# First edge pass: distances split into three bf16 parts and broadcast to all partitions by a TensorE matmul, with the PSUM window banks rearranged

A Trainium2 kernel in raw Bass, reviewed for correctness before it was run.

## The reference

~~~python
import numpy as np
import jax
import jax.numpy as jnp
def _softmax(x, axis=-1):
    return jax.nn.softmax(x, axis=axis)
def _gelu(x):
    return jax.nn.gelu(x, approximate=True)
def _silu(x):
    return jax.nn.silu(x)
def _sigmoid(x):
    return jax.nn.sigmoid(x)
def _layernorm(x, axis=-1, eps=1e-05):
    m = jnp.mean(x, axis=axis, keepdims=True)
    v = jnp.var(x, axis=axis, keepdims=True)
    return (x - m) / jnp.sqrt(v + eps)
def _scatter_add(tgt, idx, src, axis=0):
    return tgt.at[idx].add(src)
def _segment_sum(src, seg, n):
    return jax.ops.segment_sum(src, seg, n)
kernel_name = 'mk_gnn_preln_d2_gnn_r8_683596'
def setup_inputs(seed: int=0):
    np.random.seed(seed)
    _w = jnp.asarray
    def _rec_inputs():
        import jax
        import jax.numpy as jnp
        _gk = jax.random.key(seed)
        x = -0.0003713 + 1 * jax.random.normal(jax.random.fold_in(_gk, 1), (12500, 128), jnp.float32)
        _s = jax.random.randint(jax.random.fold_in(_gk, 2), (100000,), 0, 12500, jnp.int32)
        _d = jax.random.randint(jax.random.fold_in(_gk, 3), (100000,), 0, 12500, jnp.int32)
        _loop = jnp.arange(12500, dtype=jnp.int32)
        src = jnp.concatenate([_s, _d, _loop])
        dst = jnp.concatenate([_d, _s, _loop])
        _o = jnp.argsort(dst, stable=True)
        src = src[_o]
        dst = dst[_o]
        edge_attr_128 = 9.41057e-06 + 1 * jax.random.normal(jax.random.fold_in(_gk, 12), (212500, 128), jnp.float32)
        edge_weight = jax.random.uniform(jax.random.fold_in(_gk, 14), (212500,), jnp.float32, 0.0, 0.999998)
        return (x, src, dst, edge_attr_128, edge_weight)
    x, src, dst, edge_attr_128, edge_weight = _rec_inputs()
    def _L0_gnn_setup():
        import jax, jax.numpy as jnp
        import numpy as np
        N = 12500
        E = 200000
        D = 128
        key = jax.random.key(seed)
        ks = jax.random.split(key, 8)
        x = jax.random.normal(ks[0], (N, D), dtype=jnp.float32)
        edge_index = jax.random.randint(ks[1], (2, E), 0, N, dtype=jnp.int32)
        edge_attr = jax.random.normal(ks[2], (E, D), dtype=jnp.float32)
        eps = jnp.zeros((), dtype=jnp.float32)
        s = 1.0 / np.sqrt(D)
        W1 = jax.random.uniform(ks[3], (D, D), jnp.float32, -s, s)
        b1 = jax.random.uniform(ks[4], (D,), jnp.float32, -s, s)
        W2 = jax.random.uniform(ks[5], (D, D), jnp.float32, -s, s)
        b2 = jax.random.uniform(ks[6], (D,), jnp.float32, -s, s)
        return {'x': x, 'edge_index': edge_index, 'edge_attr': edge_attr, 'eps': eps, 'W1': W1, 'b1': b1, 'W2': W2, 'b2': b2}
    _L0_gnn_all = _L0_gnn_setup()
    _L0_gnn_in = {k: v for k, v in _L0_gnn_all.items() if k in ('eps', 'W1', 'b1', 'W2', 'b2')}
    del _L0_gnn_all
    def _L1_gnn_setup():
        import jax, jax.numpy as jnp
        import numpy as np
        N_NODES = 3750
        DEGREE = 16
        N_EDGES = N_NODES * DEGREE
        F = 128
        F_OUT = 128
        ONSET = 0.8
        CUTOFF = 1.0
        def _ssp(x):
            return jax.nn.softplus(x) - jnp.log(2.0).astype(x.dtype)
        def _smooth_cutoff(d):
            t = (d - ONSET) / (CUTOFF - ONSET)
            ramp = 0.5 * (jnp.cos(jnp.float32(np.pi) * t) + 1.0)
            return jnp.where(d < ONSET, 1.0, jnp.where(d > CUTOFF, 0.0, ramp))
        key = jax.random.key(seed)
        ks = jax.random.split(key, 10)
        h = jax.random.normal(ks[0], (N_NODES, F), dtype=jnp.float32)
        edge_feat = jax.random.normal(ks[1], (N_EDGES, F), dtype=jnp.float32)
        dist = jax.random.uniform(ks[2], (N_EDGES,), dtype=jnp.float32)
        src = jax.random.randint(ks[3], (N_EDGES,), 0, N_NODES, dtype=jnp.int32)
        dst = jnp.repeat(jnp.arange(N_NODES, dtype=jnp.int32), DEGREE)
        s = 1.0 / np.sqrt(F)
        W1 = jax.random.normal(ks[4], (F, F), dtype=jnp.float32) * s
        b1 = jnp.zeros((F,), dtype=jnp.float32)
        W2 = jax.random.normal(ks[5], (F, F), dtype=jnp.float32) * s
        b2 = jnp.zeros((F,), dtype=jnp.float32)
        W3 = jax.random.normal(ks[6], (F, F_OUT), dtype=jnp.float32) * s
        b3 = jnp.zeros((F_OUT,), dtype=jnp.float32)
        return {'h': h, 'edge_feat': edge_feat, 'dist': dist, 'src': src, 'dst': dst, 'W1': W1, 'b1': b1, 'W2': W2, 'b2': b2, 'W3': W3, 'b3': b3}
    _L1_gnn_all = _L1_gnn_setup()
    _L1_gnn_in = {k: v for k, v in _L1_gnn_all.items() if k in ('W1', 'b1', 'W2', 'b2', 'W3', 'b3')}
    del _L1_gnn_all
    return {'x': x, 'src': src, 'dst': dst, 'edge_attr_128': edge_attr_128, 'edge_weight': edge_weight, 'L0_gnn_eps': _L0_gnn_in['eps'], 'L0_gnn_W1': _L0_gnn_in['W1'], 'L0_gnn_b1': _L0_gnn_in['b1'], 'L0_gnn_W2': _L0_gnn_in['W2'], 'L0_gnn_b2': _L0_gnn_in['b2'], 'L1_gnn_W1': _L1_gnn_in['W1'], 'L1_gnn_b1': _L1_gnn_in['b1'], 'L1_gnn_W2': _L1_gnn_in['W2'], 'L1_gnn_b2': _L1_gnn_in['b2'], 'L1_gnn_W3': _L1_gnn_in['W3'], 'L1_gnn_b3': _L1_gnn_in['b3']}
def reference(x, src, dst, edge_attr_128, edge_weight, L0_gnn_eps, L0_gnn_W1, L0_gnn_b1, L0_gnn_W2, L0_gnn_b2, L1_gnn_W1, L1_gnn_b1, L1_gnn_W2, L1_gnn_b2, L1_gnn_W3, L1_gnn_b3):
    import jax
    import jax.numpy as jnp
    def _L0_gnn_ref(x, edge_index, edge_attr, eps, W1, b1, W2, b2):
        import jax, jax.numpy as jnp
        import numpy as np
        N = 12500
        E = 200000
        D = 128
        src = edge_index[0]
        dst = edge_index[1]
        msg = jax.nn.relu(x[src] + edge_attr)
        aggr = jax.ops.segment_sum(msg, dst, num_segments=N)
        z = (1.0 + eps) * x + aggr
        h = jax.nn.relu(z @ W1 + b1)
        return h @ W2 + b2
    def _L1_gnn_ref(h, edge_feat, dist, src, dst, W1, b1, W2, b2, W3, b3):
        import jax, jax.numpy as jnp
        import numpy as np
        N_NODES = 3750
        DEGREE = 16
        N_EDGES = N_NODES * DEGREE
        F = 128
        F_OUT = 128
        ONSET = 0.8
        CUTOFF = 1.0
        def _ssp(x):
            return jax.nn.softplus(x) - jnp.log(2.0).astype(x.dtype)
        def _smooth_cutoff(d):
            t = (d - ONSET) / (CUTOFF - ONSET)
            ramp = 0.5 * (jnp.cos(jnp.float32(np.pi) * t) + 1.0)
            return jnp.where(d < ONSET, 1.0, jnp.where(d > CUTOFF, 0.0, ramp))
        N, Fdim = h.shape
        gamma = jnp.float32(Fdim)
        muk = jnp.linspace(0.0, 1.0, Fdim, dtype=jnp.float32)
        bf = jnp.exp(-gamma * (dist[:, None] - muk) ** 2)
        bf = _ssp(bf @ W1 + b1)
        bf = _ssp(bf @ W2 + b2)
        cut = _smooth_cutoff(dist)[:, None]
        msg = h[src] * edge_feat * bf * cut
        node_h = jax.ops.segment_prod(msg, dst, num_segments=N)
        return _ssp(node_h @ W3 + b3)
    edge_index = jnp.stack([src, dst])
    h = jnp.maximum(_layernorm(x, axis=-1), 0.0)
    x = x + _L0_gnn_ref(h, edge_index, edge_attr_128, L0_gnn_eps, L0_gnn_W1, L0_gnn_b1, L0_gnn_W2, L0_gnn_b2)
    h = jnp.maximum(_layernorm(x, axis=-1), 0.0)
    x = x + _L1_gnn_ref(h, edge_attr_128, edge_weight, src, dst, L1_gnn_W1, L1_gnn_b1, L1_gnn_W2, L1_gnn_b2, L1_gnn_W3, L1_gnn_b3)
    return x
_drawn_inputs = setup_inputs
def setup_inputs(seed=0):
    import zlib
    import numpy as np
    out = dict(_drawn_inputs(seed))
    spreads = {'L1_gnn_b1': (0.0, 0.8), 'L1_gnn_b2': (0.0, 0.8), 'L1_gnn_b3': (0.0, 0.523)}
    factors = {'edge_weight': 8.0,
     'L0_gnn_b1': 8.0,
     'L0_gnn_b2': 3.525,
     'L1_gnn_W1': 8.0,
     'L1_gnn_W2': 8.0,
     'L1_gnn_W3': 8.0}
    for name, (base, spread) in spreads.items():
        noise = np.random.default_rng([zlib.crc32(name.encode()), seed]).standard_normal(out[name].shape)
        drawn = base * np.exp(spread * noise) if base else spread * noise
        out[name] = jnp.asarray(drawn.astype(out[name].dtype))
    for name, factor in factors.items():
        out[name] = (out[name] * factor).astype(out[name].dtype)
    return out
~~~

## The kernel before

This version passed the check below.

Parts that the change does not touch are left out, as marked.

~~~python
from contextlib import ExitStack
import numpy as np
import concourse.bass as bass
from concourse import mybir
F32 = mybir.dt.float32
BF16 = mybir.dt.bfloat16
I32 = mybir.dt.int32
ALU = mybir.AluOpType
ACT = mybir.ActivationFunctionType
AX_X = mybir.AxisListType.X
P = 128
T = 4
B = P * T
UNROLL = 4
LN2 = float(np.log(2.0))
LN_EPS = 1e-5
EXP_CAP = 2.0 ** 60
Z_CAP = 40.0
GAMMA = 128.0
ONSET, CUTOFF = 0.8, 1.0
EXP_LN_TABLES = 6
def fills(b, slot, ring, per):
    return per // ring * (b - slot) + per
def wait(engine, semaphore, count):
    if not isinstance(count, int) or count > 0:
        engine.wait_ge(semaphore, count)
def landed(n, slot, ring, per=16):
    return per * len(range(slot, n, ring))
def pipeline(engine, n, tail, step):
    head, whole = 2 * UNROLL, n - n % UNROLL
    for s in range(min(head, whole)):
        step(s, s % UNROLL)
    if head < whole:
        with engine.Fori(head // UNROLL, whole // UNROLL) as turn:
            for u in range(UNROLL):
                step(turn * UNROLL + u, u)
    for s in range(whole, n + tail):
        step(s, s % UNROLL)
def program(nc, x_rows, x_cols, src_t, dst_t, prev_t, next_t, dst_rows, base, dist_t, dist_rows,
            edge, mu, ident_in, iota_in, eps, W01, b01, W02, b02, W11, b11, W12, b12, W13, b13, out):
    NG = x_rows.shape[0]
    NB = edge.shape[0]
    NN = NG * B
    AW = NN + P + 1
    NC = NB * T
    CH = NC // T
    assert NB % UNROLL == 0 and CH <= B
    h0_dram = nc.dram_tensor("h0", (NN, P), F32, kind="Internal").ap()
    h1_dram = nc.dram_tensor("h1", (NN, P), F32, kind="Internal").ap()
    x1_dram = nc.dram_tensor("x1_cols", (NG, P, B), F32, kind="Internal").ap()
    filt_dram = nc.dram_tensor("filtered_edges", (NB, P, B), F32, kind="Internal").ap()
    with ExitStack() as ctx:
        def sb(name, shape, dt=F32):
            return ctx.enter_context(nc.sbuf_tensor(name, shape, dt))
        def sem(name):
            return ctx.enter_context(nc.semaphore(name))
        def sems(name, n):
            return [sem(f"{name}{i}") for i in range(n)]
        bank = [ctx.enter_context(nc.psum_tensor(f"bank{i}", [P, B], F32)) for i in range(8)]
        ident = sb("ident", [P, P])
        iota = sb("iota", [P, B])
        ones = sb("ones", [P, P])
        ones_bf = sb("ones_bf", [P, P], BF16)
        neg_mu = sb("neg_mu", [P, 1])
        one_eps = sb("one_eps", [P, 1])
        half_pi = sb("half_pi", [P, 1])
        ln_eps = sb("ln_eps", [P, 1])
        w01, w02, w11, w12, w13 = (sb(n, [P, P]) for n in ("w01", "w02", "w11", "w12", "w13"))
        c01, c02, c11, c12, c13 = (sb(n, [P, 1]) for n in ("c01", "c02", "c11", "c12", "c13"))
        c11m, c12m, c13m = (sb(n, [P, 1]) for n in ("c11m", "c12m", "c13m"))
        place = sb("place", [P, NB, T])
        end_place = sb("end_place", [P, NB, T])
        cut_start = sb("cut_start", [P, NC])
        cut_rest = sb("cut_rest", [P, NC])
        code = sb("code", [1, NB], I32)
        acc = sb("acc", [P, AW])
        ga = [sb(f"gathered{i}", [P, B]) for i in range(4)]
        eb = [sb(f"edges{i}", [P, B]) for i in range(4)]
        mb = [sb(f"message{i}", [P, B]) for i in range(2)]
        hot = [sb(f"hot{i}", [P, B]) for i in range(2)]
        db = [sb(f"dist{i}", [P, B]) for i in range(2)]
        bf = [sb(f"basis{i}", [P, B]) for i in range(2)]
        pair = [sb(f"logs{i}", [P, 2 * B]) for i in range(2)]
        y1, y2 = [t[:, 0:B] for t in pair], [t[:, B:2 * B] for t in pair]
        a1 = [sb(f"hidden{i}", [P, B]) for i in range(2)]
        fo = [sb(f"filtered{i}", [P, B]) for i in range(2)]
        rest_rows, start_rows = mb, db
        rest, start = bf + y1, a1 + y2
        group = y1 + y2
        scan, scan_rows = fo, [sb(f"scan_rows{i}", [P, B]) for i in range(2)]
        win = [sb(f"window{i}", [P, P]) for i in range(2)]
        idx = [sb(f"idx{i}", [P, T], I32) for i in range(4)]
        stats = [sb(f"stats{i}", [P, T, 6]) for i in range(2)]
        mv = [sb(f"mean_var{i}", [P, T, 2]) for i in range(4)]
        rstd = [sb(f"rstd{i}", [P, T]) for i in range(4)]
        newton = [sb(f"newton{i}", [P, T]) for i in range(4)]
        shift = [sb(f"shift{i}", [P, T]) for i in range(4)]
        dst_i = sb("dst_i", [P, NC], I32)
        prev_i = sb("prev_i", [P, NC], I32)
# ... lines 100 to 102 left out
        bad_n = sb("bad_n", [1, NB])
        first_in = sem("first_in")
        const_in = sem("const_in")
        ends_set = sem("ends_set")
        setup_v = sem("setup_v")
        clamped = sem("clamped")
        cos_done = sem("cos_done")
        bad_ready = sem("bad_ready")
        bad_sum = sem("bad_sum")
        bad_read = sem("bad_read")
        bias_ready = sem("bias_ready")
        codes_ready = sem("codes_ready")
        cuts_ready = sem("cuts_ready")
        xa_in, xb_in, xc_in = sems("xa_in", 4), sems("xb_in", 4), sems("xc_in", 4)
        a_mv, a_rstd, a_shift, a_norm, a_turned, a_acc, a_log, a_newton = (sem("a_" + n) for n in (
            "mv", "rstd", "shift", "norm", "turned", "acc", "log", "newton"))
        b_hid, b_relu, b_mlp, b_x1, b_turned, b_mv, b_rstd, b_shift, b_norm, b_log, b_newton = (
            sem("b_" + n) for n in (
                "hid", "relu", "mlp", "x1", "turned", "mv", "rstd", "shift", "norm", "log", "newton"))
        c_z, c_cap, c_exp, c_log, c_ssp, c_sum = (sem("c_" + n) for n in (
            "z", "cap", "exp", "log", "ssp", "sum"))
        h0_out, h1_out = (sems(n, 2) for n in ("h0_out", "h1_out"))
        x1_out, out_out = (sems(n, 4) for n in ("x1_out", "out_out"))
        acc_ones = sem("acc_ones")
        gathers_due, edge_loops = sem("gathers_due"), sem("edge_loops")
        idx0_in, e_in = sems("idx0_in", 4), sems("e_in", 4)
        dist_in, g0_in, filt_out = sems("dist_in", 2), sems("g0_in", 4), sems("filt_out", 2)
        added, hot0, relu0, turned0, win0, acc0 = (sem(n) for n in (
            "added", "hot0", "relu0", "turned0", "win0", "acc0"))
        squared, basis = sem("squared"), sem("basis")
        z1_done, z2_done, exp_pair, cap_pair, log_pair, ssp1, ssp2 = (sem(n) for n in (
            "z1_done", "z2_done", "exp_pair", "cap_pair", "log_pair", "ssp1", "ssp2"))
        e_turned, filtered = sem("e_turned"), sem("filtered")
        idx1_in, f_in, g1_in = (sems(n, 4) for n in ("idx1_in", "f_in", "g1_in"))
        masked, h_turned, start_done, rest_done, scanned = (sem(n) for n in (
            "masked", "h_turned", "start_done", "rest_done", "scanned"))
        scan_turned, scan_copied, hot1, win1, no_end, acc1 = (sem(n) for n in (
            "scan_turned", "scan_copied", "hot1", "win1", "no_end", "acc1"))
        block = ctx.enter_context(nc.Block())
        first_consts = [(ident[:], ident_in), (one_eps[:], eps)]
        consts = [
            (dist_e[:], dist_t), (iota[:], iota_in), (neg_mu[:], mu),
            (w01[:], W01), (w02[:], W02), (w11[:], W11), (w12[:], W12), (w13[:], W13),
            (c01[:], b01), (c02[:], b02), (c11[:], b11), (c12[:], b12), (c13[:], b13),
# ... lines 147 to 149 left out
        FIRST, CONSTS = 16 * len(first_consts), 16 * len(consts)
# ... lines 151 to 161 left out
        def _(sp):
            def norm_x(s, u):
                if isinstance(s, int) and s == 1:
                    for tile, dram in first_consts:
                        sp.dma_start(tile, dram).then_inc(first_in, 16)
                if live(s, 0, NG):
                    wait(sp, a_norm, s - 3)
                    sp.dma_start(ga[u][:], x_rows[bass.ds(s, 1)].rearrange("a p c -> (a p) c")).then_inc(xa_in[u], 16)
                if live(s, 3, NG):
                    j, k = s - 3, (u - 3) % 2
                    wait(sp, a_norm, j + 1)
                    sp.dma_start(h0_dram[bass.ds(j * B, B), :].rearrange("(p t) f -> p (t f)", t=T),
                                 mb[k][:]).then_inc(h0_out[k], 16)
            pipeline(sp, NG, 3, norm_x)
            def edges_0(s, u):
                if live(s, 0, NB):
                    wait(sp, g0_in[u], fills(s, u, 4, 64) - 64)
                    sp.dma_start(idx[u][:], src_t[bass.ds(s, 1)].rearrange("a p t -> (a p) t")).then_inc(idx0_in[u], 16)
                if live(s, 1, NB):
                    b, k = s - 1, (u - 1) % 2
                    wait(sp, squared, b - 1)
                    sp.dma_start(db[k][:], dist_rows[bass.ds(b, 1), :].to_broadcast([P, B])).then_inc(dist_in[k], 16)
                if live(s, 2, NB):
                    b, r = s - 2, (u - 2) % 4
                    wait(sp, added, b - 3)
                    wait(sp, e_turned, b - 3)
                    sp.dma_start(eb[r][:], edge[bass.ds(b, 1)].rearrange("a p c -> (a p) c")).then_inc(e_in[r], 16)
                if live(s, 6, NB):
                    b, k = s - 6, u % 2
                    wait(sp, filtered, b + 1)
                    sp.dma_start(filt_dram[bass.ds(b, 1)].rearrange("a p c -> (a p) c"), fo[k][:]).then_inc(filt_out[k], 16)
            pipeline(sp, NB, 6, edges_0)
            def mlp_0(s, u):
                if live(s, 0, NG):
                    wait(sp, b_x1, s - 3)
                    sp.dma_start(eb[u][:], x_cols[bass.ds(s, 1)].rearrange("a p c -> (a p) c")).then_inc(xb_in[u], 16)
                if live(s, 4, NG):
                    j = s - 4
                    wait(sp, b_x1, j + 1)
                    sp.dma_start(x1_dram[bass.ds(j, 1)].rearrange("a p c -> (a p) c"), group[u][:]).then_inc(x1_out[u], 16)
                if live(s, 7, NG):
                    j, k = s - 7, (u - 7) % 2
                    wait(sp, b_norm, j + 1)
                    sp.dma_start(h1_dram[bass.ds(j * B, B), :].rearrange("(p t) f -> p (t f)", t=T),
                                 mb[k][:]).then_inc(h1_out[k], 16)
            sp.wait_ge(e_turned, NB)
            pipeline(sp, NG, 7, mlp_0)
            for k in range(2):
                sp.wait_ge(filt_out[k], 16 * NB // 2)
            def edges_1(s, u):
                if live(s, 0, NB):
                    r = u
                    wait(sp, g1_in[r], fills(s, r, 4, 64) - 64)
                    sp.dma_start(idx[r][:], src_t[bass.ds(s, 1)].rearrange("a p t -> (a p) t")).then_inc(idx1_in[r], 16)
                    wait(sp, rest_done, s - 3)
                    sp.dma_start(eb[r][:], filt_dram[bass.ds(s, 1)].rearrange("a p c -> (a p) c")).then_inc(f_in[r], 16)
            sp.wait_ge(b_x1, NG)
            pipeline(sp, NB, 0, edges_1)
            def last(s, u):
                if live(s, 0, NG):
                    wait(sp, c_sum, s - 3)
                    sp.dma_start(eb[u][:], x1_dram[bass.ds(s, 1)].rearrange("a p c -> (a p) c")).then_inc(xc_in[u], 16)
                if live(s, 2, NG):
                    j, r = s - 2, (u - 2) % 4
                    wait(sp, c_sum, j + 1)
                    sp.dma_start(out[bass.ds(j, 1)].rearrange("a p c -> (a p) c"), ga[r][:]).then_inc(out_out[r], 16)
            sp.wait_ge(rest_done, NB)
            for r in range(4):
# ... lines 230 to 234 left out
            for r in range(4):
                sp.wait_ge(out_out[r], landed(NG, r, 4))
        @block.gpsimd
        def _(pool):
            def gather_0(s, u):
                wait(pool, idx0_in[u], fills(s, u, 4, 16))
                wait(pool, added, s - 3)
                pool.sem_inc(gathers_due, 1)
                for t in range(T):
                    pool.indirect_dma_start(
                        out=ga[u][:, t * P:(t + 1) * P], out_offset=None, in_=h0_dram,
                        in_offset=bass.IndirectOffsetOnAxis(ap=idx[u][:, t:t + 1], axis=0)).then_inc(g0_in[u], 16)
            for tile, dram in consts:
                pool.dma_start(tile, dram).then_inc(const_in, 16)
            pool.wait_ge(a_norm, NG)
            for k in range(2):
                pool.wait_ge(h0_out[k], landed(NG, k, 2))
            pipeline(pool, NB, 0, gather_0)
            def gather_1(s, u):
                wait(pool, idx1_in[u], fills(s, u, 4, 16))
                wait(pool, masked, s - 3)
                pool.sem_inc(gathers_due, 1)
                for t in range(T):
                    pool.indirect_dma_start(
                        out=ga[u][:, t * P:(t + 1) * P], out_offset=None, in_=h1_dram,
                        in_offset=bass.IndirectOffsetOnAxis(ap=idx[u][:, t:t + 1], axis=0)).then_inc(g1_in[u], 16)
            pool.wait_ge(b_hid, NG)
            nc.gpsimd.memset(acc[:], 1.0).then_inc(acc_ones, 1)
            for k in range(2):
                pool.wait_ge(h1_out[k], landed(NG, k, 2))
            pipeline(pool, NB, 0, gather_1)
            def add_x1(s, u):
                wait(pool, c_ssp, s + 1)
                wait(pool, xc_in[u], fills(s, u, 4, 16))
                wait(pool, out_out[u], fills(s, u, 4, 16) - 16)
                nc.gpsimd.tensor_tensor(ga[u][:], group[u][:], eb[u][:], ALU.add).then_inc(c_sum, 1)
            pool.wait_ge(masked, NB)
            pipeline(pool, NG, 0, add_x1)
        @block.scalar
        def _(act):
# ... lines 275 to 280 left out
            def near_rstd(r, log_done, rstd_done, j):
                nc.scalar.activation(rstd[r][:], mv[r][:, :, 1], ACT.Ln, bias=ln_eps[:]).then_inc(log_done, 1)
                wait(act, log_done, j + 1)
                nc.scalar.activation(rstd[r][:], rstd[r][:], ACT.Exp, scale=-0.5).then_inc(rstd_done, 1)
# ... lines 285 to 289 left out
            def norm_a(s, u):
                if live(s, 2, NG):
                    j, k = s - 2, u % 2
                    wait(act, a_shift, j + 1)
                    wait(act, h0_out[k], fills(j, k, 2, 16) - 16)
                    wait(act, a_turned, j - 1)
                    norm(k, (u - 2) % 4, ga[(u - 2) % 4]).then_inc(a_norm, 1)
# ... lines 297 to 299 left out
            pipeline(act, NG, 2, norm_a)
            def edges_0(s, u):
                if live(s, 2, NB + 2):
                    wait(act, cap_pair, s - 1)
                    z = logs(s, 2, u % 2)
                    nc.scalar.activation(z, z, ACT.Ln, bias=0.5, scale=0.5).then_inc(log_pair, 1)
                if live(s, 2, NB):
                    b, k = s - 2, u % 2
                    wait(act, added, b + 1)
                    nc.scalar.activation(mb[k][:], mb[k][:], ACT.Relu).then_inc(relu0, 1)
                if live(s, 0, NB):
                    k = u % 2
                    wait(act, dist_in[k], fills(s, k, 2, 16))
                    wait(act, z1_done, s - 1)
                    nc.scalar.activation(bf[k][:], db[k][:], ACT.Square, bias=neg_mu[:]).then_inc(squared, 1)
                if live(s, 1, NB):
                    b, k = s - 1, (u - 1) % 2
                    wait(act, z1_done, b + 1)
                    wait(act, ssp1, b - 1)
                    done = nc.scalar.activation(y1[k][:], bank[k][:], ACT.Exp, bias=c11[:])
                    if not live(s, 3, NB):
                        done.then_inc(exp_pair, 1)
                if live(s, 3, NB):
                    b, k = s - 3, (u - 3) % 2
                    wait(act, z2_done, b + 1)
                    wait(act, ssp2, b - 1)
                    nc.scalar.activation(y2[k][:], bank[2 + k][:], ACT.Exp, bias=c12[:]).then_inc(exp_pair, 1)
                if live(s, 0, NB):
                    k = u % 2
                    wait(act, squared, s + 1)
                    nc.scalar.activation(bf[k][:], bf[k][:], ACT.Exp, scale=-GAMMA).then_inc(basis, 1)
            act.wait_ge(bias_ready, 1)
            act.wait_ge(a_turned, NG)
# ... lines 333 to 335 left out
            def mlp_0(s, u):
                if live(s, 0, NG):
                    wait(act, b_hid, s + 1)
                    wait(act, b_mlp, s - 1)
                    nc.scalar.activation(bf[u % 2][:], bank[u % 2][:], ACT.Relu, bias=c01[:]).then_inc(b_relu, 1)
                if live(s, 4, NG):
                    j, k = s - 4, u % 2
                    wait(act, b_shift, j + 1)
                    wait(act, h1_out[k], fills(j, k, 2, 16) - 16)
                    norm(k, u, bank[4 + u]).then_inc(b_norm, 1)
                if live(s, 2, NG):
# ... lines 347 to 351 left out
            act.wait_ge(clamped, 1)
            nc.scalar.activation(cut_rest[:], cut_rest[:], ACT.Sin, bias=half_pi[:], scale=-float(np.pi)).then_inc(cos_done, 1)
            exp_ln_tables()
            def edges_1(s, u):
                if live(s, 4, NB):
                    b, k = s - 4, u % 2
                    wait(act, win1, b + 1)
                    wait(act, acc1, b - 1)
                    nc.scalar.activation(win[k][:], bank[6 + k][:, P:2 * P], ACT.Copy, bias=1.0, scale=-1.0).then_inc(no_end, 1)
                if live(s, 3, NB):
                    b, k = s - 3, (u - 3) % 2
# ... lines 363 to 365 left out
                if live(s, 0, NB):
                    k = u % 2
                    wait(act, g1_in[u], fills(s, u, 4, 64))
                    wait(act, h_turned, s - 1)
                    for t in range(T):
# ... lines 371 to 373 left out
                        last = nc.scalar.activation(rest_rows[k][:, t * P:(t + 1) * P], ga[u][:, t * P:(t + 1) * P], ACT.Copy,
                                                    scale=cut_rest[:, bass.ds(s * T + t, 1)])
                    last.then_inc(masked, 1)
            act.wait_ge(b_norm, NG)
            for k in range(2):
                act.wait_ge(h1_out[k], landed(NG, k, 2))
            pipeline(act, NB, 4, edges_1)
            def last(s, u):
                wait(act, c_cap, s + 1)
                nc.scalar.activation(group[u][:], group[u][:], ACT.Exp).then_inc(c_exp, 1)
                wait(act, c_exp, s + 1)
                nc.scalar.activation(group[u][:], group[u][:], ACT.Ln, bias=0.5, scale=0.5).then_inc(c_log, 1)
            pipeline(act, NG, 0, last)
        @block.tensor
        def _(pe):
            def turn(out_bank, tile_of):
                for t in range(T):
                    last = nc.tensor.transpose(out_bank[:, t * P:(t + 1) * P], tile_of(t), ident[:])
                return last
            def turn_a(s, u):
                k = u % 2
                wait(pe, a_norm, s + 1)
                wait(pe, a_acc, s - 3)
                turn(bank[u], lambda t: mb[k][:, t * P:(t + 1) * P]).then_inc(a_turned, 1)
            pe.wait_ge(first_in, FIRST)
            pipeline(pe, NG, 0, turn_a)
            pe.wait_ge(bad_ready, 1)
            bad = cut_start
            for c in range(T):
                last = nc.tensor.matmul(bank[4 + c][0:1, 0:CH], ones[:, 0:1], bad[:, c * CH:(c + 1) * CH],
                                        start=True, stop=True)
            last.then_inc(bad_sum, 1)
            def edges_0(s, u):
                if live(s, 1, NB):
                    b, k = s - 1, (u - 1) % 2
                    wait(pe, basis, b + 1)
                    wait(pe, ssp1, b - 1)
                    nc.tensor.matmul(bank[k][:], w11[:], bf[k][:], start=True, stop=True).then_inc(z1_done, 1)
                if live(s, 3, NB):
                    b, k = s - 3, (u - 3) % 2
                    wait(pe, ssp1, b + 1)
                    wait(pe, ssp2, b - 1)
                    nc.tensor.matmul(bank[2 + k][:], w12[:], a1[k][:], start=True, stop=True).then_inc(z2_done, 1)
                if live(s, 4, NB):
                    b, r = s - 4, u % 4
                    wait(pe, e_in[r], fills(b, r, 4, 16))
                    wait(pe, filtered, b)
                    turn(bank[4], lambda t: eb[r][:, t * P:(t + 1) * P]).then_inc(e_turned, 1)
                if live(s, 2, NB):
                    b, k = s - 2, u % 2
                    wait(pe, relu0, b + 1)
                    wait(pe, acc0, b)
                    turn(bank[5], lambda t: mb[k][:, t * P:(t + 1) * P])
                    wait(pe, hot0, b + 1)
                    for t in range(T):
                        last = nc.tensor.matmul(bank[6 + k][:, 0:P], mb[k][:, t * P:(t + 1) * P],
                                                hot[k][:, t * P:(t + 1) * P], start=(t == 0), stop=(t == T - 1))
                    last.then_inc(win0, 1)
            pe.wait_ge(bad_read, 1)
            pe.wait_ge(a_acc, NG)
            pipeline(pe, NB, 4, edges_0)
            def mlp_0(s, u):
                if live(s, 0, NG):
                    k = u % 2
                    wait(pe, b_relu, s - 1)
                    nc.tensor.matmul(bank[k][:], w01[:], acc[:, bass.ds(s * B + 1, B)], start=True, stop=True).then_inc(b_hid, 1)
                if live(s, 1, NG):
                    j, k = s - 1, (u - 1) % 2
                    wait(pe, b_relu, j + 1)
                    wait(pe, b_x1, j - 1)
                    nc.tensor.matmul(bank[2 + k][:], w02[:], bf[k][:], start=True, stop=True).then_inc(b_mlp, 1)
                if live(s, 2, NG):
                    j, r = s - 2, (u - 2) % 4
# ... lines 447 to 452 left out
            def edges_1(s, u):
                if live(s, 1, NB):
# ... lines 455 to 457 left out
                    turn(bank[k], lambda t: start_rows[k][:, t * P:(t + 1) * P])
                    turn(bank[2 + k], lambda t: rest_rows[k][:, t * P:(t + 1) * P]).then_inc(h_turned, 1)
                if live(s, 2, NB):
                    b, k = s - 2, u % 2
# ... lines 462 to 464 left out
                if live(s, 3, NB):
# ... lines 466 to 473 left out
                    for t in range(T):
                        last = nc.tensor.matmul(bank[6 + k][:, P:2 * P], ones_bf[:], halves[:, t, :, 1],
                                                start=(t == 0), stop=(t == T - 1))
                    last.then_inc(win1, 1)
            pe.wait_ge(b_norm, NG)
            pipeline(pe, NB, 3, edges_1)
            def last_product(s, u):
                wait(pe, c_ssp, s - 3)
                nc.tensor.matmul(bank[u][:], w13[:], acc[:, bass.ds(s * B + 1, B)], start=True, stop=True).then_inc(c_z, 1)
            pe.wait_ge(acc1, NB)
            pipeline(pe, NG, 0, last_product)
        @block.vector
        def _(dve):
# ... lines 487 to 491 left out
            V = nc.vector
# ... lines 493 to 500 left out
            def moments(j, k, r, group, mv_done, old_j, old_r, newton_done, shift_done):
                q, y = newton[old_r][:], rstd[old_r][:]
                for t in range(T):
                    if live(j, 0, NG):
                        V.bn_stats(stats[k][:, t, :], group[:, t * P:(t + 1) * P])
                    if live(old_j, 0, NG):
                        if t == 0:
                            V.scalar_tensor_tensor(q, mv[old_r][:, :, 1], LN_EPS, y, ALU.add, ALU.mult).then_inc(newton_done, 1)
                        else:
                            wait(dve, newton_done, old_j * 4 + t)
                        if t == 1:
                            V.tensor_tensor(q, q, y, ALU.mult).then_inc(newton_done, 1)
                        if t == 2:
                            V.tensor_scalar(q, q, -0.5, 1.5, ALU.mult, ALU.add).then_inc(newton_done, 1)
                        if t == 3:
                            V.tensor_tensor(y, y, q, ALU.mult).then_inc(newton_done, 1)
                if live(j, 0, NG):
                    dve.drain()
                    for t in range(T):
                        last = V.bn_aggr(mv[r][:, t, :], stats[k][:, t, :])
                    last.then_inc(mv_done, 1)
                if live(old_j, 0, NG):
                    wait(dve, newton_done, old_j * 4 + 4)
                    V.scalar_tensor_tensor(shift[old_r][:], mv[old_r][:, :, 0], -1.0, y, ALU.mult, ALU.mult).then_inc(shift_done, 1)
            def norm_a(s, u):
# ... lines 526 to 530 left out
                if live(s, 0, NG):
                    wait(dve, xa_in[u], fills(s, u, 4, 16))
                    wait(dve, a_norm, s - 3)
                if live(s, 1, NG):
# ... lines 535 to 540 left out
            V.tensor_scalar(c12m[:], c12[:], -LN2, None, ALU.add)
            V.tensor_scalar(c13m[:], c13[:], -LN2, None, ALU.add).then_inc(bias_ready, 1)
            flat_place, bad, base_e = place[:].rearrange("p b t -> p (b t)"), cut_start[:], base_i[:].unsqueeze(2).to_broadcast([P, NB, T])
            V.tensor_tensor(bad, dst_i[:], prev_i[:], ALU.is_lt)
            link(V.tensor_tensor(place[:], dst_i[:].rearrange("p (b t) -> p b t", t=T), base_e, ALU.subtract))
            link(V.scalar_tensor_tensor(bad, flat_place, 0.0, bad, ALU.is_lt, ALU.add))
            V.scalar_tensor_tensor(bad, flat_place, float(P - 1), bad, ALU.is_gt, ALU.add).then_inc(bad_ready, 1)
            dve.wait_ge(bad_sum, 1)
            per = NB // T
# ... lines 550 to 553 left out
            dve.wait_ge(bad_read, 1)
            V.scalar_tensor_tensor(code[:], base_i[0:1, :], 1.0, bad_n[:], ALU.add, ALU.mult).then_inc(codes_ready, 1)
            def code_of(b):
                return dve.value_load(code[0:1, bass.ds(b, 1)], min_val=0, max_val=AW - P)
            def into_acc(first, ready, window, one_edge, done):
                with dve.If(first >= 1):
                    ready()
                    window(acc[:, bass.ds(first, P)]).then_inc(done, 1)
                with dve.Else():
                    ready()
# ... lines 564 to 572 left out
            def edges_0(s, u):
# ... lines 574 to 579 left out
                if live(s, 0, NB):
                    k = u % 2
                    wait(dve, g0_in[u], fills(s, u, 4, 64))
                    wait(dve, e_in[u], fills(s, u, 4, 16))
                    V.tensor_tensor(mb[k][:], ga[u][:], eb[u][:], ALU.add).then_inc(added, 1)
                    V.tensor_tensor(rows(hot[k]), rows(iota), place[:, bass.ds(s, 1), :].rearrange("p a t -> p (a t)").unsqueeze(2).to_broadcast([P, T, P]),
                                    ALU.is_equal).then_inc(hot0, 1)
                if live(s, 1, NB):
                    b, k = s - 1, (u - 1) % 2
                    def ready():
                        wait(dve, win0, b + 1)
                        wait(dve, acc0, b)
                    def window(columns):
                        return V.tensor_tensor(columns, columns, bank[6 + k][:, 0:P], ALU.add)
                    def one_edge(p, t):
                        column = node(b, p, t)
                        V.tensor_tensor(column, column, bank[5][:, bass.ds(p + t * P, 1)], ALU.add)
                    into_acc(first, ready, window, one_edge, acc0)
                if live(s, 0, NB + 2):
                    wait(dve, log_pair, s + 1)
                if live(s, 2, NB):
                    b, k = s - 2, u % 2
                    wait(dve, filt_out[k], fills(b, k, 2, 16) - 16)
                    V.scalar_tensor_tensor(fo[k][:], bank[2 + k][:], c12m[:], y2[k][:], ALU.add, ALU.max).then_inc(ssp2, 1)
                if live(s, 0, NB):
                    k = u % 2
                    V.scalar_tensor_tensor(a1[k][:], bank[k][:], c11m[:], y1[k][:], ALU.add, ALU.max).then_inc(ssp1, 1)
                if live(s, 2, NB):
                    b, k = s - 2, u % 2
# ... lines 609 to 616 left out
            def mlp_0(s, u):
                if live(s, 0, NG):
                    k = u % 2
                    wait(dve, b_mlp, s + 1)
                    wait(dve, xb_in[u], fills(s, u, 4, 16))
                    wait(dve, b_turned, s - 3)
                    wait(dve, x1_out[u], fills(s, u, 4, 16) - 16)
                    V.scalar_tensor_tensor(group[u][:], bank[2 + k][:], c02[:], eb[u][:], ALU.add, ALU.add).then_inc(b_x1, 1)
                if live(s, 1, NG):
                    wait(dve, b_turned, s)
                    wait(dve, b_norm, s - 4)
                if live(s, 2, NG):
                    wait(dve, b_rstd, s - 1)
                r = (u - 1) % 4
                moments(s - 1, r % 2, r, bank[4 + r], b_mv, s - 2, (u - 2) % 4, b_newton, b_shift)
            dve.wait_ge(squared, NB)
            pipeline(dve, NG, 2, mlp_0)
            link(V.tensor_scalar(cut_rest[:], dist_e[:], ONSET, CUTOFF, ALU.max, ALU.min))
            V.tensor_scalar(cut_rest[:], cut_rest[:], -ONSET, 1.0 / (CUTOFF - ONSET), ALU.add, ALU.mult).then_inc(clamped, 1)
            starts, ends, flat_end = prev_i[:].bitcast(F32), next_i[:].bitcast(F32), end_place[:].rearrange("p b t -> p (b t)")
            V.tensor_tensor(starts, dst_i[:], prev_i[:], ALU.not_equal)
            V.tensor_tensor(ends, dst_i[:], next_i[:], ALU.not_equal)
            dve.wait_ge(cos_done, 1)
            link(V.tensor_scalar(cut_rest[:], cut_rest[:], 1.0, 0.5, ALU.add, ALU.mult))
            link(V.scalar_tensor_tensor(cut_rest[:], dist_e[:], CUTOFF, cut_rest[:], ALU.is_le, ALU.mult))
            link(V.scalar_tensor_tensor(cut_rest[:], dist_e[:], ONSET, cut_rest[:], ALU.is_lt, ALU.max))
            link(V.tensor_tensor(cut_start[:], cut_rest[:], starts, ALU.mult))
            link(V.tensor_tensor(cut_rest[:], cut_rest[:], cut_start[:], ALU.subtract))
            V.scalar_tensor_tensor(flat_end, place[:].rearrange("p b t -> p (b t)"), 1.0, ends, ALU.add, ALU.mult).then_inc(cuts_ready, 1)
            dve.wait_ge(cuts_ready, 1)
            link(V.tensor_scalar(flat_end, flat_end, -1.0, None, ALU.add))
            def edges_1(s, u):
                if live(s, 4, NB):
# ... lines 650 to 655 left out
                if live(s, 4, NB):
                    b, k, r = s - 4, u % 2, u % 4
                    def ready():
                        wait(dve, no_end, b + 1)
                        wait(dve, acc1, b)
                    def window(columns):
                        V.tensor_tensor(win[k][:], win[k][:], bank[6 + k][:, 0:P], ALU.add)
                        dve.drain()
# ... lines 664 to 670 left out
                if live(s, 1, NB):
                    b, k, r = s - 1, (u - 1) % 2, (u - 1) % 4
                    wait(dve, h_turned, b + 1)
                    wait(dve, f_in[r], fills(b, r, 4, 16))
                    wait(dve, acc1, b - 3)
                    V.tensor_tensor(in_edge_order(start[r]), rows(bank[k]), rows(eb[r]), ALU.mult).then_inc(start_done, 1)
                    V.tensor_tensor(in_edge_order(rest[r]), rows(bank[2 + k]), rows(eb[r]), ALU.mult).then_inc(rest_done, 1)
                    wait(dve, rest_done, b + 1)
                    wait(dve, scan_turned, b - 1)
                    V.tensor_tensor_scan(scan[k][:], rest[r][:], start[r][:], 0.0, ALU.mult, ALU.add).then_inc(scanned, 1)
            dve.wait_ge(acc_ones, 1)
            for r in range(4):
                dve.wait_ge(x1_out[r], landed(NG, r, 4))
            pipeline(dve, NB, 4, edges_1)
            def last_group(s, u):
                if live(s, 0, NG):
                    wait(dve, c_z, s + 1)
                    wait(dve, c_sum, s - 3)
                    V.tensor_scalar(group[u][:], bank[u][:], c13[:], Z_CAP, ALU.add, ALU.min).then_inc(c_cap, 1)
                if live(s, 1, NG):
                    j, r = s - 1, (u - 1) % 4
                    wait(dve, c_log, j + 1)
                    V.scalar_tensor_tensor(group[r][:], bank[r][:], c13m[:], group[r][:], ALU.add, ALU.max).then_inc(c_ssp, 1)
            dve.wait_ge(masked, NB)
            pipeline(dve, NG, 1, last_group)
def kernel(x, src, dst, edge_attr_128, edge_weight, L0_gnn_eps, L0_gnn_W1, L0_gnn_b1, L0_gnn_W2,
# ... lines 697 to 720 left out
    arrays = {
# ... lines 722 to 732 left out
        "iota": np.broadcast_to(np.tile(np.arange(P, dtype=np.float32), T), (P, B)),
# ... lines 734 to 742 left out
    args = [nc.dram_tensor("in_" + name, a.shape, mybir.dt.from_np(a.dtype), kind="ExternalInput").ap()
            for name, a in arrays.items()]
    out = nc.dram_tensor("out_cols", (groups, P, B), F32, kind="ExternalOutput").ap()
# ... lines 746 to 750 left out
~~~

## The change

The first edge pass used to load each batch's 512 distances with a DMA broadcast to 128 partitions. The new version has GpSimd split all distances once into three bf16 parts, whose sum is the fp32 value, and store them in DRAM. Each batch then loads only a [3, 512] tile, and a K=3 matmul against ones spreads it over the partitions into bank 7, where ScalarE squares it. To free bank 7, both scatter windows of the first edge pass move into bank 6.

~~~diff
--- before.py
+++ after.py
@@ -17,8 +17,9 @@
 EXP_CAP = 2.0 ** 60
 Z_CAP = 40.0
 GAMMA = 128.0
 ONSET, CUTOFF = 0.8, 1.0
+PARTS = 3
 EXP_LN_TABLES = 6
 def fills(b, slot, ring, per):
     return per // ring * (b - slot) + per
 def wait(engine, semaphore, count):
@@ -43,12 +44,14 @@
     NN = NG * B
     AW = NN + P + 1
     NC = NB * T
     CH = NC // T
-    assert NB % UNROLL == 0 and CH <= B
+    NQ = NB // 4
+    assert NB % UNROLL == 0 and CH <= B and NQ <= P
     h0_dram = nc.dram_tensor("h0", (NN, P), F32, kind="Internal").ap()
     h1_dram = nc.dram_tensor("h1", (NN, P), F32, kind="Internal").ap()
     x1_dram = nc.dram_tensor("x1_cols", (NG, P, B), F32, kind="Internal").ap()
+    dist_dram = nc.dram_tensor("dist_parts", (NB, PARTS, B), BF16, kind="Internal").ap()
     filt_dram = nc.dram_tensor("filtered_edges", (NB, P, B), F32, kind="Internal").ap()
     with ExitStack() as ctx:
         def sb(name, shape, dt=F32):
             return ctx.enter_context(nc.sbuf_tensor(name, shape, dt))
@@ -77,15 +80,15 @@
         ga = [sb(f"gathered{i}", [P, B]) for i in range(4)]
         eb = [sb(f"edges{i}", [P, B]) for i in range(4)]
         mb = [sb(f"message{i}", [P, B]) for i in range(2)]
         hot = [sb(f"hot{i}", [P, B]) for i in range(2)]
-        db = [sb(f"dist{i}", [P, B]) for i in range(2)]
+        parts = [sb(f"dist_parts{i}", [PARTS, B], BF16) for i in range(4)]
         bf = [sb(f"basis{i}", [P, B]) for i in range(2)]
         pair = [sb(f"logs{i}", [P, 2 * B]) for i in range(2)]
         y1, y2 = [t[:, 0:B] for t in pair], [t[:, B:2 * B] for t in pair]
         a1 = [sb(f"hidden{i}", [P, B]) for i in range(2)]
         fo = [sb(f"filtered{i}", [P, B]) for i in range(2)]
-        rest_rows, start_rows = mb, db
+        rest_rows, start_rows = mb, [sb(f"start_rows{i}", [P, B]) for i in range(2)]
         rest, start = bf + y1, a1 + y2
         group = y1 + y2
         scan, scan_rows = fo, [sb(f"scan_rows{i}", [P, B]) for i in range(2)]
         win = [sb(f"window{i}", [P, P]) for i in range(2)]
@@ -125,12 +128,13 @@
         x1_out, out_out = (sems(n, 4) for n in ("x1_out", "out_out"))
         acc_ones = sem("acc_ones")
         gathers_due, edge_loops = sem("gathers_due"), sem("edge_loops")
         idx0_in, e_in = sems("idx0_in", 4), sems("e_in", 4)
-        dist_in, g0_in, filt_out = sems("dist_in", 2), sems("g0_in", 4), sems("filt_out", 2)
+        quarter_in, split, parts_out = sem("quarter_in"), sem("split"), sems("parts_out", 2)
+        dist_in, g0_in, filt_out = sems("dist_in", 4), sems("g0_in", 4), sems("filt_out", 2)
         added, hot0, relu0, turned0, win0, acc0 = (sem(n) for n in (
             "added", "hot0", "relu0", "turned0", "win0", "acc0"))
-        squared, basis = sem("squared"), sem("basis")
+        spread, squared, basis = sem("spread"), sem("squared"), sem("basis")
         z1_done, z2_done, exp_pair, cap_pair, log_pair, ssp1, ssp2 = (sem(n) for n in (
             "z1_done", "z2_done", "exp_pair", "cap_pair", "log_pair", "ssp1", "ssp2"))
         e_turned, filtered = sem("e_turned"), sem("filtered")
         idx1_in, f_in, g1_in = (sems(n, 4) for n in ("idx1_in", "f_in", "g1_in"))
@@ -177,11 +181,11 @@
                 if live(s, 0, NB):
                     wait(sp, g0_in[u], fills(s, u, 4, 64) - 64)
                     sp.dma_start(idx[u][:], src_t[bass.ds(s, 1)].rearrange("a p t -> (a p) t")).then_inc(idx0_in[u], 16)
                 if live(s, 1, NB):
-                    b, k = s - 1, (u - 1) % 2
-                    wait(sp, squared, b - 1)
-                    sp.dma_start(db[k][:], dist_rows[bass.ds(b, 1), :].to_broadcast([P, B])).then_inc(dist_in[k], 16)
+                    b, r = s - 1, (u - 1) % 4
+                    wait(sp, spread, b - 3)
+                    sp.dma_start(parts[r][:], dist_dram[bass.ds(b, 1)].rearrange("a k c -> (a k) c")).then_inc(dist_in[r], 16)
                 if live(s, 2, NB):
                     b, r = s - 2, (u - 2) % 4
                     wait(sp, added, b - 3)
                     wait(sp, e_turned, b - 3)
@@ -189,8 +193,10 @@
                 if live(s, 6, NB):
                     b, k = s - 6, u % 2
                     wait(sp, filtered, b + 1)
                     sp.dma_start(filt_dram[bass.ds(b, 1)].rearrange("a p c -> (a p) c"), fo[k][:]).then_inc(filt_out[k], 16)
+            for k in range(2):
+                sp.wait_ge(parts_out[k], 16 * 2)
             pipeline(sp, NB, 6, edges_0)
             def mlp_0(s, u):
                 if live(s, 0, NG):
                     wait(sp, b_x1, s - 3)
@@ -245,8 +251,25 @@
                         out=ga[u][:, t * P:(t + 1) * P], out_offset=None, in_=h0_dram,
                         in_offset=bass.IndirectOffsetOnAxis(ap=idx[u][:, t:t + 1], axis=0)).then_inc(g0_in[u], 16)
             for tile, dram in consts:
                 pool.dma_start(tile, dram).then_inc(const_in, 16)
+            for q in range(4):
+                pool.dma_start(eb[q][0:NQ, :], dist_rows[q * NQ:(q + 1) * NQ, :]).then_inc(quarter_in, 16)
+            pool.wait_ge(quarter_in, 16 * 4)
+            for q in range(4):
+                k = q % 2
+                left, halves = eb[q][0:NQ, :], pair[k][0:NQ, :].bitcast(BF16)
+                if q >= 2:
+                    pool.wait_ge(parts_out[k], 16)
+                for i in range(PARTS):
+                    part = halves[:, i * B:(i + 1) * B]
+                    nc.gpsimd.tensor_copy(part, left).then_inc(split, 1)
+                    pool.wait_ge(split, q * (2 * PARTS - 1) + 2 * i + 1)
+                    if i < PARTS - 1:
+                        nc.gpsimd.tensor_tensor(left, left, part, ALU.subtract).then_inc(split, 1)
+                        pool.wait_ge(split, q * (2 * PARTS - 1) + 2 * i + 2)
+                pool.dma_start(dist_dram[q * NQ:(q + 1) * NQ].rearrange("b k c -> b (k c)"),
+                               halves[:, 0:PARTS * B]).then_inc(parts_out[k], 16)
             pool.wait_ge(a_norm, NG)
             for k in range(2):
                 pool.wait_ge(h0_out[k], landed(NG, k, 2))
             pipeline(pool, NB, 0, gather_0)
@@ -308,11 +331,11 @@
                     wait(act, added, b + 1)
                     nc.scalar.activation(mb[k][:], mb[k][:], ACT.Relu).then_inc(relu0, 1)
                 if live(s, 0, NB):
                     k = u % 2
-                    wait(act, dist_in[k], fills(s, k, 2, 16))
+                    wait(act, spread, s + 1)
                     wait(act, z1_done, s - 1)
-                    nc.scalar.activation(bf[k][:], db[k][:], ACT.Square, bias=neg_mu[:]).then_inc(squared, 1)
+                    nc.scalar.activation(bf[k][:], bank[7][:], ACT.Square, bias=neg_mu[:]).then_inc(squared, 1)
                 if live(s, 1, NB):
                     b, k = s - 1, (u - 1) % 2
                     wait(act, z1_done, b + 1)
                     wait(act, ssp1, b - 1)
@@ -403,8 +426,12 @@
                 last = nc.tensor.matmul(bank[4 + c][0:1, 0:CH], ones[:, 0:1], bad[:, c * CH:(c + 1) * CH],
                                         start=True, stop=True)
             last.then_inc(bad_sum, 1)
             def edges_0(s, u):
+                if live(s, 0, NB):
+                    wait(pe, dist_in[u], fills(s, u, 4, 16))
+                    wait(pe, squared, s)
+                    nc.tensor.matmul(bank[7][:], ones_bf[0:PARTS, :], parts[u][:], start=True, stop=True).then_inc(spread, 1)
                 if live(s, 1, NB):
                     b, k = s - 1, (u - 1) % 2
                     wait(pe, basis, b + 1)
                     wait(pe, ssp1, b - 1)
@@ -425,9 +452,9 @@
                     wait(pe, acc0, b)
                     turn(bank[5], lambda t: mb[k][:, t * P:(t + 1) * P])
                     wait(pe, hot0, b + 1)
                     for t in range(T):
-                        last = nc.tensor.matmul(bank[6 + k][:, 0:P], mb[k][:, t * P:(t + 1) * P],
+                        last = nc.tensor.matmul(bank[6][:, k * P:(k + 1) * P], mb[k][:, t * P:(t + 1) * P],
                                                 hot[k][:, t * P:(t + 1) * P], start=(t == 0), stop=(t == T - 1))
                     last.then_inc(win0, 1)
             pe.wait_ge(bad_read, 1)
             pe.wait_ge(a_acc, NG)
@@ -589,9 +616,9 @@
                     def ready():
                         wait(dve, win0, b + 1)
                         wait(dve, acc0, b)
                     def window(columns):
-                        return V.tensor_tensor(columns, columns, bank[6 + k][:, 0:P], ALU.add)
+                        return V.tensor_tensor(columns, columns, bank[6][:, k * P:(k + 1) * P], ALU.add)
                     def one_edge(p, t):
                         column = node(b, p, t)
                         V.tensor_tensor(column, column, bank[5][:, bass.ds(p + t * P, 1)], ALU.add)
                     into_acc(first, ready, window, one_edge, acc0)
@@ -628,9 +655,8 @@
                 if live(s, 2, NG):
                     wait(dve, b_rstd, s - 1)
                 r = (u - 1) % 4
                 moments(s - 1, r % 2, r, bank[4 + r], b_mv, s - 2, (u - 2) % 4, b_newton, b_shift)
-            dve.wait_ge(squared, NB)
             pipeline(dve, NG, 2, mlp_0)
             link(V.tensor_scalar(cut_rest[:], dist_e[:], ONSET, CUTOFF, ALU.max, ALU.min))
             V.tensor_scalar(cut_rest[:], cut_rest[:], -ONSET, 1.0 / (CUTOFF - ONSET), ALU.add, ALU.mult).then_inc(clamped, 1)
             starts, ends, flat_end = prev_i[:].bitcast(F32), next_i[:].bitcast(F32), end_place[:].rearrange("p b t -> p (b t)")
~~~

## The check

The check is the build for the chip, then a run in the instruction-level simulator with its race detector on. The run must end, and the outputs must be finite and agree with the reference within bounds. The ways it can end:

A. it passes
B. a data race: two accesses to the same memory (SBUF, PSUM or DRAM) that nothing orders, a PSUM bank conflict among them
C. a semaphore race: a wait that different increments can meet, or an increment or clear that is not ordered with a wait and can change what the wait sees
D. deadlock or hang: instructions wait on each other for ever, whether the build finds the cycle, the simulator stops, or the run times out
E. NaN or inf turns up in an output or on the way
F. wrong values: finite, but they differ from the reference by more than the check allows
G. a read of memory that was never written or still holds another tile's data, or an access out of bounds
H. the build refuses the kernel: no space, an operand or instruction that the hardware rules do not allow, or a check of the builder such as low-precision accumulation
I. the chip stops the program with an error

## The review, before the run

**Bank 7 (riskiest, single-buffered).** PE writes it after `wait(pe, squared, s)`, so squares 0..s-1 are done. ACT reads it after `wait(act, spread, s + 1)`. The two strictly alternate.
- Before: the `bad` sums also used bank 7, and `pe.wait_ge(bad_read, 1)` precedes the loop.
- After: `mlp_0` turns into `bank[4 + r]`. PE has by then waited for `basis` = NB, and ACT issues that basis step only after `wait(act, squared, s + 1)`. The last Square is therefore finished.

**Bank 6.** Windows now sit at columns `k * P` of one bank, so PE writing batch b could meet DVE reading batch b-1. The existing `wait(pe, acc0, b)` before `turn(bank[5], ...)` already requires windows 0..b-1 to be consumed. DVE reads only after `win0` reaches b+1. The first matmul of a window clears written-bits across the whole bank (Trainium skill, PSUM page). No other group is open there, and old data has been read.

**Deadlock.** PE trip s now starts with spread(s), which needs dist(s) and squared(s-1).
- squared(s-1) comes from ACT trip s-1. The z1(s-1) matmul in the same PE trip already needed basis(s-1) from that trip.
- ACT trip s needs spread(s), the first operation of PE trip s. It already needed z1(s-1) from that trip for its Exp.
- The tightest chain is filtered(b) in DVE, which needs e_turn(b) in PE trip b+4 and so now dist(b+4), loaded in SP trip b+5. SP needs gather(b+1), spread(b), and from trip b+4 only e_turn(b-2) and filtered(b-2). All are older, so no cycle forms.

**`parts` ring.** SP loads batch b into slot b%4 after `spread` ≥ b-3, so batch b-4 has been read. PE waits `fills(s, u, 4, 16)`: 16, 32, 48 and so on. Only one load per semaphore is in flight. Slots agree: SP uses `(u - 1) % 4` for b = s-1, PE uses `u` for b = s.

**GpSimd split.** Each quarter makes five `split` increments, and the waits are 5q+1 to 5q+5. `quarter_in` is waited at its full 64. `pair[k]` is rewritten for q ≥ 2 only after `parts_out[k]` ≥ 16. SP waits for 32 on both semaphores before the loop. That orders the DRAM writes before the loads, and the use of `eb` before the edge loads. ACT's first write to `y1` follows through dist_in, spread, squared, basis and z1.

**Shapes.** About 212500/512 batches, padded to a multiple of four, gives NB = 416 and NQ = 104. `halves` has 2048 bf16 columns and uses 1536. The output is 512 fp32 columns, one bank. Four `parts` tiles add 4 KiB per partition to an estimated 170 KiB.

**Numerics.** Three 8-bit significands cover fp32's 24 bits and each residual is exact, so the sum rebuilds the distance to at worst about one rounding. The distances are below 8. Only a non-finite padding value would break the subtraction, and the old path had no reason for one.

**Removed `dve.wait_ge(squared, NB)`.** DVE still waits for `log_pair` up to NB+2, which is ACT's last step of the pass, so the removed wait was implied. `start_rows` now has its own storage.

**Least trust.** `ones_bf` is now read in the first pass, and its fill lies in lines not shown. `ones` is read by PE after `bad_ready`, an increment by DVE. If `ones_bf` is filled beside it in the DVE preamble, the same wait covers it. The mixed fp32/bf16 subtract on GpSimd is the other place that rests on the builder. Neither shows a concrete fault.

Chances: A 82%, B 5%, C 2%, D 3%, E 1%, F 2%, G 2%, H 3%, I 0%.

Forecast: A

## The result

The version passed the check.

## An earlier try

An earlier version of this change failed with a semaphore race:

~~~text
SemaphoreRace: Pool (I-760) waits for semaphore $174 parts_out >= 16, which can be met by Pool (I-747) (incremented it to 16) and also by Pool (I-758) (incremented it to 32): on hardware the wait may pass after either.
~~~

From that version to this one:

~~~diff
--- before.py
+++ after.py
@@ -123,19 +123,19 @@
             sem("b_" + n) for n in (
                 "hid", "relu", "mlp", "x1", "turned", "mv", "rstd", "shift", "norm", "log", "newton"))
         c_z, c_cap, c_exp, c_log, c_ssp, c_sum = (sem("c_" + n) for n in (
             "z", "cap", "exp", "log", "ssp", "sum"))
         h0_out, h1_out = (sems(n, 2) for n in ("h0_out", "h1_out"))
         x1_out, out_out = (sems(n, 4) for n in ("x1_out", "out_out"))
         acc_ones = sem("acc_ones")
         gathers_due, edge_loops = sem("gathers_due"), sem("edge_loops")
         idx0_in, e_in = sems("idx0_in", 4), sems("e_in", 4)
-        quarter_in, split, parts_out = sem("quarter_in"), sem("split"), sem("parts_out")
+        quarter_in, split, parts_out = sem("quarter_in"), sem("split"), sems("parts_out", 2)
         dist_in, g0_in, filt_out = sems("dist_in", 4), sems("g0_in", 4), sems("filt_out", 2)
         added, hot0, relu0, turned0, win0, acc0 = (sem(n) for n in (
             "added", "hot0", "relu0", "turned0", "win0", "acc0"))
         spread, squared, basis = sem("spread"), sem("squared"), sem("basis")
         z1_done, z2_done, exp_pair, cap_pair, log_pair, ssp1, ssp2 = (sem(n) for n in (
             "z1_done", "z2_done", "exp_pair", "cap_pair", "log_pair", "ssp1", "ssp2"))
         e_turned, filtered = sem("e_turned"), sem("filtered")
         idx1_in, f_in, g1_in = (sems(n, 4) for n in ("idx1_in", "f_in", "g1_in"))
         masked, h_turned, start_done, rest_done, scanned = (sem(n) for n in (
@@ -188,19 +188,20 @@
                 if live(s, 2, NB):
                     b, r = s - 2, (u - 2) % 4
                     wait(sp, added, b - 3)
                     wait(sp, e_turned, b - 3)
                     sp.dma_start(eb[r][:], edge[bass.ds(b, 1)].rearrange("a p c -> (a p) c")).then_inc(e_in[r], 16)
                 if live(s, 6, NB):
                     b, k = s - 6, u % 2
                     wait(sp, filtered, b + 1)
                     sp.dma_start(filt_dram[bass.ds(b, 1)].rearrange("a p c -> (a p) c"), fo[k][:]).then_inc(filt_out[k], 16)
-            sp.wait_ge(parts_out, 16 * 4)
+            for k in range(2):
+                sp.wait_ge(parts_out[k], 16 * 2)
             pipeline(sp, NB, 6, edges_0)
             def mlp_0(s, u):
                 if live(s, 0, NG):
                     wait(sp, b_x1, s - 3)
                     sp.dma_start(eb[u][:], x_cols[bass.ds(s, 1)].rearrange("a p c -> (a p) c")).then_inc(xb_in[u], 16)
                 if live(s, 4, NG):
                     j = s - 4
                     wait(sp, b_x1, j + 1)
                     sp.dma_start(x1_dram[bass.ds(j, 1)].rearrange("a p c -> (a p) c"), group[u][:]).then_inc(x1_out[u], 16)
@@ -249,31 +250,31 @@
                     pool.indirect_dma_start(
                         out=ga[u][:, t * P:(t + 1) * P], out_offset=None, in_=h0_dram,
                         in_offset=bass.IndirectOffsetOnAxis(ap=idx[u][:, t:t + 1], axis=0)).then_inc(g0_in[u], 16)
             for tile, dram in consts:
                 pool.dma_start(tile, dram).then_inc(const_in, 16)
             for q in range(4):
                 pool.dma_start(eb[q][0:NQ, :], dist_rows[q * NQ:(q + 1) * NQ, :]).then_inc(quarter_in, 16)
             pool.wait_ge(quarter_in, 16 * 4)
             for q in range(4):
-                high = pair[q % 2][0:NQ, :].bitcast(BF16)
-                left, k = eb[q][0:NQ, :], q % 2
+                k = q % 2
+                left, halves = eb[q][0:NQ, :], pair[k][0:NQ, :].bitcast(BF16)
                 if q >= 2:
-                    pool.wait_ge(parts_out, 16 * (q - 1))
+                    pool.wait_ge(parts_out[k], 16)
                 for i in range(PARTS):
-                    part = high[:, i * B:(i + 1) * B]
+                    part = halves[:, i * B:(i + 1) * B]
                     nc.gpsimd.tensor_copy(part, left).then_inc(split, 1)
                     pool.wait_ge(split, q * (2 * PARTS - 1) + 2 * i + 1)
                     if i < PARTS - 1:
                         nc.gpsimd.tensor_tensor(left, left, part, ALU.subtract).then_inc(split, 1)
                         pool.wait_ge(split, q * (2 * PARTS - 1) + 2 * i + 2)
                 pool.dma_start(dist_dram[q * NQ:(q + 1) * NQ].rearrange("b k c -> b (k c)"),
-                               high[:, 0:PARTS * B]).then_inc(parts_out, 16)
+                               halves[:, 0:PARTS * B]).then_inc(parts_out[k], 16)
             pool.wait_ge(a_norm, NG)
             for k in range(2):
                 pool.wait_ge(h0_out[k], landed(NG, k, 2))
             pipeline(pool, NB, 0, gather_0)
             def gather_1(s, u):
                 wait(pool, idx1_in[u], fills(s, u, 4, 16))
                 wait(pool, masked, s - 3)
                 pool.sem_inc(gathers_due, 1)
                 for t in range(T):
~~~

## Which parts matter

Each of these was run through the same check:

- the change without its part at lines 193 to 249 (from `pipeline(sp, NB, 6, edges_0)`) of the kernel before: produced NaN or inf ("NonfiniteError: dist_parts has 1536 nan elements, 100%")

## Why

The version passed. One earlier try and one run with a part left out bear directly on it. The rest is argued from code.

**`parts_out`, decided by the earlier try.** Pool stores four quarters and uses each `pair[k]` twice. With one semaphore, q=2 waited for `16 * (q - 1)` = 16 while the stores of q=0 and q=1 could both be open.

One quarter is 11 instructions: five operations on `split`, five waits and one store. That is the gap from I-747 to I-758, so these fit as the stores of q=0 and q=1. The tool says the wait "can be met by" either. A pass caused by q=1's store would let `tensor_copy` overwrite `pair[0]` while q=0's store may still be reading it. The Trainium skill's DMA page gives the reason: transfers do not complete in order of issue.

Now each `k` has its own semaphore. At `pool.wait_ge(parts_out[k], 16)` only the store of quarter q-2 has incremented it. The next increment comes from a store issued after that wait. SP's `sp.wait_ge(parts_out[k], 16 * 2)` is then met only when both stores on that semaphore are complete.

`quarter_in` does let four loads share one semaphore. Its only wait is the full `16 * 4`, so no partial count is trusted.

**Filling `dist_dram`, shown by the part left out.** Without the part at lines 193 to 249, the run gave "dist_parts has 1536 nan elements, 100%". 1536 is 3 × 512, one batch's parts. The part holds both Pool's split and SP's two waits, so it shows that the Pool block is the data's only source. SP's waits removed alone: not run.

**Bank 7.** PE writes after `wait(pe, squared, s)` and ACT reads after `wait(act, spread, s + 1)`. With one buffer the two alternate. A wait for `s - 1`, as two buffers would allow, would let the matmul write the bank while Square reads it (not run).

**Bank 6.** Both windows now share a bank, and `start=(t == 0)` clears the written-bits of the whole bank. `wait(pe, acc0, b)` stands before both the transposes and the window matmuls, so windows 0..b-1 have been consumed. It already had to be this strict for the single `bank[5]`. A wait for `b - 1` would let PE write bank 6 while DVE reads the other window's columns (not run).

**`parts` ring.** Batch b loads after `wait(sp, spread, b - 3)`, so batch b-4 has left slot `b % 4`. Its load was already awaited by PE, so each `dist_in[r]` has one load open.

**Storage used early.** Pool uses `eb` and `pair` as scratch. SP's waits precede `pipeline(sp, NB, 6, edges_0)`, which orders the edge loads. ACT's first write of `y1` follows through `dist_in`, `spread`, `squared`, `basis` and `z1_done`.

**Numerics.** Three bf16 significands of eight bits cover fp32's 24. With two parts the error would be near 2^-17 relative, before a Square and an exponent scaled by `GAMMA` (not run).

**Not settled.** Each PSUM wait, the removed `dve.wait_ge(squared, NB)` and the choice of three parts rest on the pass of the whole and on reading. So does the filling of `ones_bf`, which lies in lines left out.

## On a chip

The pass leaves open whether the bf16 rounding in GpSimd's `tensor_copy`, its mixed fp32 and bf16 subtract and the K=3 sum on TensorE give the same bits on a chip; nothing shown settles this. The sharing of banks 6 and 7 rests on semaphores attached to the matmul, Square and add themselves in the code, which the Trainium skill's PSUM page names as the correct completion signal.

## The review in hindsight

The forecast of A was right. It rested largely on the waits found for the two banks: the strict alternation of `spread` and `squared` on bank 7, and `wait(pe, acc0, b)` covering the new neighbours in bank 6. The deadlock trace also holds. Its list of what SP needs before loading dist(b+4) leaves out added(b-2), which `wait(sp, added, b - 3)` asks for in trip b+4. That is older too, so the conclusion stands; the other items agree with the waits in `edges_0`.

There is one thin place. For `parts_out` the review wrote "`pair[k]` is rewritten for q ≥ 2 only after `parts_out[k]` ≥ 16" and did not count how many stores could be open on that semaphore. The earlier try failed on exactly this count. The review made the count for `dist_in` ("Only one load per semaphore is in flight"). The same sentence for `parts_out` would have closed letter C for that semaphore by argument. Listing the increments issued before the wait shows it: only quarter q-2's store on `parts_out[k]`.

Its two stated doubts, the fill of `ones_bf` and the mixed-dtype subtract, did not stop this check.

## What to carry to other kernels

When a ring of buffers is drained by DMAs, list for each wait every DMA already issued on that semaphore. If a count below the full total can be reached by more than one of them, give each slot its own semaphore, as the repair of `parts_out` did, and make the list again for each of them. Waiting for the full total of a shared semaphore, as with `quarter_in`, passed the same check. When two PSUM buffers are moved into one bank, check again that the writer waits for the reader of the neighbouring columns, because collisions and written-bits go by bank and quadrant.
